# A change to a kernel

A Trainium2 kernel in raw Bass for eight cores. Each change is traced through the code before it is run; then its result is given, and at the end why.

## The inputs

From the reference program:

~~~python
kernel_name = 'mk_seq_postln_d1_jaxref_1024_aa1f2e'
def setup_inputs(seed: int = 0):
    np.random.seed(seed)
    _w = jnp.asarray
    def _L0_attn_setup():
        import jax, jax.numpy as jnp
        import numpy as np
        B, T, D = (8, 2048, 1024)
        K_SIZE = 1024
        key = jax.random.key(seed)
        ks = jax.random.split(key, 4)
        s = 0.02
        return {'minibatch': jax.random.normal(ks[0], (B, T, D), dtype=jnp.float32), 'Wq': jax.random.normal(ks[1], (D, K_SIZE), dtype=jnp.float32) * s, 'bq': jnp.zeros((K_SIZE,), dtype=jnp.float32), 'Wk': jax.random.normal(ks[2], (D, K_SIZE), dtype=jnp.float32) * s, 'bk': jnp.zeros((K_SIZE,), dtype=jnp.float32), 'Wv': jax.random.normal(ks[3], (D, D), dtype=jnp.float32) * s, 'bv': jnp.zeros((D,), dtype=jnp.float32)}
    _L0_attn_in = _L0_attn_setup()
    def _L0_ffn_setup():
        import jax, jax.numpy as jnp
        import numpy as np
        D_MODEL = 1024
        M = 64
        INNER = 16
        key = jax.random.key(seed)
        ks = jax.random.split(key, 9)
        def init(k, shape, fan_in):
            bound = 1.0 / np.sqrt(fan_in)
            return jax.random.uniform(k, shape, jnp.float32, -bound, bound)
        x = jax.random.normal(ks[0], (16, 4096, D_MODEL), dtype=jnp.float32)
        Win = init(ks[1], (D_MODEL, M), D_MODEL)
        bin_ = init(ks[2], (M,), D_MODEL)
        W1 = init(ks[3], (M, INNER), 1)
        b1 = init(ks[4], (M, INNER), 1)
        W2 = init(ks[5], (M, INNER), INNER)
        b2 = init(ks[6], (M,), INNER)
        Wout = init(ks[7], (M, D_MODEL), M)
        bout = init(ks[8], (D_MODEL,), M)
        return {'x': x, 'Win': Win, 'bin_': bin_, 'W1': W1, 'b1': b1, 'W2': W2, 'b2': b2, 'Wout': Wout, 'bout': bout}
    _L0_ffn_in = _L0_ffn_setup()
    _d = {
        "L0_attn_minibatch": _L0_attn_in["minibatch"],
        "L0_attn_Wq": _L0_attn_in["Wq"],
        "L0_attn_bq": _L0_attn_in["bq"],
        "L0_attn_Wk": _L0_attn_in["Wk"],
        "L0_attn_bk": _L0_attn_in["bk"],
        "L0_attn_Wv": _L0_attn_in["Wv"],
        "L0_attn_bv": _L0_attn_in["bv"],
        "L0_ffn_Win": _L0_ffn_in["Win"],
        "L0_ffn_bin_": _L0_ffn_in["bin_"],
        "L0_ffn_W1": _L0_ffn_in["W1"],
        "L0_ffn_b1": _L0_ffn_in["b1"],
        "L0_ffn_W2": _L0_ffn_in["W2"],
        "L0_ffn_b2": _L0_ffn_in["b2"],
        "L0_ffn_Wout": _L0_ffn_in["Wout"],
        "L0_ffn_bout": _L0_ffn_in["bout"],
    }
    _x0 = _d["L0_attn_minibatch"]
    _d["L0_attn_minibatch"] = jax.random.normal(jax.random.fold_in(jax.random.key(seed), 1), (8, 2048, 1024), dtype=_x0.dtype)
    del _x0
    return _d
~~~

## The kernel

This version passes the check below. Parts that the changes do not touch are left out, as marked.

~~~python
import numpy as np
import concourse.bass as bass
import concourse.mybir as mybir
from concourse.bass_utils import run_bass_kernel_spmd
from contextlib import ExitStack
F32 = mybir.dt.float32
BF16 = mybir.dt.bfloat16
AF = mybir.ActivationFunctionType
ALU = mybir.AluOpType
AX = mybir.AxisListType
T, D = 2048, 1024
NT, NDC = 16, 8
M, INNER = 64, 16
NXS = 8
VS = D + M
CW = [T - 128 * jc for jc in range(NT)]
COFF = [sum(CW[:jc]) for jc in range(NT)]
PTOT = sum(CW)
NCH = [2 if w > 1024 else 1 for w in CW]
CH0 = [sum(NCH[:jc]) for jc in range(NT)]
LATE = 12
TQ = {12: 0, 13: 0, 14: 0, 15: 2, 16: 5}
NRA = 5
BANK6, BANK7 = 6 * 512, 7 * 512
def chunk(jc, c):
    return COFF[jc] + 1024 * c, min(1024, CW[jc] - 1024 * c)
def big_slots():
    slot, n = {}, 0
    for s in range(LATE):
        for c in range(NCH[s]):
            slot["s", s, c] = n % 3
# ... lines 32 to 40 left out
    slot["o", 9] = slot["k", 15]
    for s in range(LATE, NT + 1):
        if s < NT:
            slot["s", s, 0] = 2
        slot["r", s - 1] = s % 2
        slot["o", s - 2] = 2
    slot["o", 15] = 1
    return slot
SLOT = big_slots()
BASE = [0, 1024, 2048]
def build_nc(debug=False):
    nc = bass.Bass("TRN2", target_bir_lowering=False)
    def din(name, shape):
        return nc.dram_tensor(name, shape, F32, kind="ExternalInput").ap()
# ... lines 55 to 72 left out
    z_h = nc.dram_tensor("z", [T, D], F32, kind="ExternalOutput").ap()
    left, right, sems = ExitStack(), ExitStack(), ExitStack()
    def sbl(name, shape, dtype):
        return left.enter_context(nc.sbuf_tensor(name + "_sb", shape, dtype, side="left"))
    def sem(name):
        return sems.enter_context(nc.semaphore(name))
    ps = left.enter_context(nc.psum_tensor("ps", [128, 4096], F32))
    xT = sbl("xT", [128, NDC * T], BF16)
    Kp = sbl("Kp", [128, NDC * T], BF16)
    V = sbl("V", [128, NT * VS], BF16)
    P = sbl("P", [128, PTOT], BF16)
    B = sbl("B", [128, NDC * D], BF16)
# ... lines 85 to 90 left out
    WU = sbl("WU", [128, NDC * 65], BF16)
# ... lines 92 to 104 left out
    c_s = sbl("c_s", [128, 16], F32)
    eps = sbl("eps", [128, 1], F32)
    nm0 = sbl("nm0", [128, 16], F32)
    nm1 = sbl("nm1", [128, 16], F32)
# ... lines 109 to 115 left out
    ysum = sbl("ysum", [128, 32], F32)
    nmean = sbl("nmean", [128, 32], F32)
    ssq = sbl("ssq", [128, 32], F32)
    lnv = sbl("lnv", [128, 32], F32)
    rstd = sbl("rstd", [128, 32], F32)
    sb2 = sbl("sb2", [128, 2 * 128], BF16)
    gTs = sbl("gTs", [M + 1, 2 * 128], BF16)
    r1 = ExitStack()
    wv = r1.enter_context(nc.sbuf_tensor("wv_sb", [128, NDC * D], BF16, side="right"))
    wkT = r1.enter_context(nc.sbuf_tensor("wkT_sb", [128, NDC * D], BF16, side="right"))
    wqT = r1.enter_context(nc.sbuf_tensor("wqT_sb", [128, NDC * D], BF16, side="right"))
# ... lines 127 to 135 left out
    bvrh = B[M:M + 1, 4096:5120]
    sWv = [[sem(f"sWv{vt}_{k}") for k in range(8)] for vt in range(2)]
    sX0 = [sem(f"sX0_{k}") for k in range(8)]
    sX1 = [sem(f"sX1_{k}") for k in range(8)]
    sX2 = [sem(f"sX2_{k}") for k in range(4)]
    sX3 = [sem(f"sX3_{k}") for k in range(4)]
    sBv, sWvT, aX1 = sem("sBv"), sem("sWvT"), sem("aX1")
    sWk = [sem(f"sWk{k}") for k in range(8)]
    sWq = [sem(f"sWq{k}") for k in range(8)]
    sCst, sFfn, sFb, sWin, sZst = sem("sCst"), sem("sFfn"), sem("sFb"), sem("sWin"), sem("sZst")
    sXs = [sem(f"sXs{k}") for k in range(NXS)]
    pV, pCs, pB, pW, pU, pK, pVw = (sem("pV"), sem("pCs"), sem("pB"), sem("pW"), sem("pU"),
                                    sem("pK"), sem("pVw"))
    pS, pSp, pR, pT, pG, pO = sem("pS"), sem("pSp"), sem("pR"), sem("pT"), sem("pG"), sem("pO")
    vX0, vV, vRep, vWc, vWu, vU, vVw, vSet, vOne = (
        sem("vX0"), sem("vV"), sem("vRep"), sem("vWc"), sem("vWu"), sem("vU"), sem("vVw"),
        sem("vSet"), sem("vOne"))
    vB1, vH, pB2 = sem("vB1"), sem("vH"), sem("pB2")
    vMax, vMin, vEb, vSum, vRc, vR0, vSc = (sem("vMax"), sem("vMin"), sem("vEb"), sem("vSum"),
                                            sem("vRc"), sem("vR0"), sem("vSc"))
    vY, vNm, vS, vG, vZp, vNm2, vZ = (sem("vY"), sem("vNm"), sem("vS"), sem("vG"), sem("vZp"),
                                      sem("vNm2"), sem("vZ"))
    aWv, aB, aK, aEx, aF0, aSq, aLn, aRs, aH, aSq2, aLn2, aRs2 = (
        sem("aWv"), sem("aB"), sem("aK"), sem("aEx"), sem("aF0"), sem("aSq"), sem("aLn"),
        sem("aRs"), sem("aH"), sem("aSq2"), sem("aLn2"), sem("aRs2"))
    pRh, pOh, vBn, vMv = sem("pRh"), sem("pOh"), sem("vBn"), sem("vMv")
    vRh, vZh, aNb, aZ = sem("vRh"), sem("vZh"), sem("aNb"), sem("aZ")
    vBr, pBv, aBv = sem("vBr"), sem("pBv"), sem("aBv")
    emptied = {}
    def pair(k):
        return ps[:, k * 1024:(k + 1) * 1024]
    csum = ps[:, BANK7:BANK7 + 64]
    bvwp = ps[:, BANK6 + 64:BANK6 + 128]
    wp, up, qkp = BANK6 + 128, BANK6 + 136, BANK6 + 144
    VWP = (1024, 1024 + 512, BANK6 + 256)
    BP = (0, 1, 2, 3, 0, 1, 2, 0)
    KP = (0, 1, 2, 0)
    VWT = ((0, 7), (7, 7), (14, 2))
    with nc.Block() as block:
        xT3 = xT[:, :].rearrange("p (c t) -> p c t", c=NDC)
        xt4 = xt_h.rearrange("b c p t -> b p c t")
        V3 = V[:, :].rearrange("p (t v) -> p t v", t=NT)
        WU3 = WU[:, :].rearrange("p (c m) -> p c m", c=NDC)
        @block.gpsimd
        def _(g):
            g.wait_ge(sX1[2], 16)
            for b, sXb in ((2, sX2), (3, sX3)):
                for k in range(4):
                    g.dma_start(out=xT3[:, 2 * k:2 * k + 2, b * 512:b * 512 + 512],
                                in_=xt4[b, :, 2 * k:2 * k + 2, :]).then_inc(sXb[k], 16)
            g.dma_start(out=bqkv[:, :], in_=bqkv_h).then_inc(sCst, 16)
            for kc in range(NDC):
                g.dma_start(out=wkT[:, kc * D:(kc + 1) * D],
                            in_=wkT_h[kc * 128:(kc + 1) * 128, :]).then_inc(sWk[kc], 16)
                g.dma_start(out=wqT[:, kc * D:(kc + 1) * D],
                            in_=wqT_h[kc * 128:(kc + 1) * 128, :]).then_inc(sWq[kc], 16)
            g.wait_ge(aX1, 8)
            g.dma_start(out=wvT.rearrange("p (c o) -> p c o", c=NDC),
                        in_=wvT_h.rearrange("(c p) o -> p c o", p=128)).then_inc(sWvT, 16)
            g.dma_start(out=mask[:, :], in_=mask_h).then_inc(sFfn, 16)
            g.dma_start(out=ident[:, :], in_=ident_h).then_inc(sFfn, 16)
            g.dma_start(out=wout[0:M, :], in_=wout_h).then_inc(sFfn, 16)
            g.dma_start(out=wout[M:M + 1, :], in_=boutr_h).then_inc(sFfn, 16)
        @block.tensor
        def _(t):
            def vmm(tt, vt, kc, k):
                return t.matmul(ps[:, k * 1024 + vt * 512:k * 1024 + vt * 512 + 512],
                                xT[:, kc * T + tt * 128:kc * T + tt * 128 + 128],
                                wv[:, kc * D + vt * 512:kc * D + vt * 512 + 512],
                                start=(kc == 0), stop=(kc == 7))
# ... lines 206 to 212 left out
            def vpass(b, vt):
                for kc in range(NDC):
                    landed(b, vt, kc)
                    for i in range(4):
                        if kc == 0 and b == 0 and i == 3:
                            t.wait_ge(aBv, 1)
                        if kc == 0 and b >= 1:
                            t.wait_ge(vV, 8 * (b - 1) + 4 * vt + i + 1)
                        ins = vmm(4 * b + i, vt, kc, i)
                        if kc == 7:
                            ins.then_inc(pV, 1)
            def landed(b, vt, kc):
                if b == 0:
                    if vt == 0:
                        t.wait_ge(vX0, kc + 1)
                    t.wait_ge(aWv, 8 * vt + kc + 1)
                if b == 1 and vt == 0:
                    t.wait_ge(aX1, kc + 1)
                if b >= 2 and vt == 0:
                    t.wait_ge((sX2, sX3)[b - 2][kc // 2], 16)
# ... lines 233 to 236 left out
            def bmm(dc, h, kc):
                o = BP[dc] * 1024 + h * 512
                return t.matmul(ps[:, o:o + 512],
                                wkT[:, kc * D + dc * 128:kc * D + dc * 128 + 128],
                                wqT[:, kc * D + h * 512:kc * D + h * 512 + 512],
                                start=(kc == 0), stop=(kc == 7))
# ... lines 243 to 338 left out
        def _(v):
            v.memset(onesm[:, :], -1.0 / D).then_inc(vOne, 1)
            v.memset(eps[:, :], 1e-5).then_inc(vSet, 1)
            v.memset(gTs[M:M + 1, :], 1.0).then_inc(vSet, 1)
            v.wait_ge(sBv, 16)
            v.tensor_copy(bvrh, bvrf).then_inc(vBr, 1)
            for kc in range(NDC):
                v.wait_ge(sX0[kc], 16)
                v.tensor_copy(xT3[:, kc, 0:512], x0f[:, kc * 512:(kc + 1) * 512]).then_inc(vX0, 1)
            v.wait_ge(aBv, 1)
            for n in range(32):
                tt, vt = 4 * (n // 8) + n % 4, n // 4 % 2
                v.wait_ge(pV, n + 1)
                v.tensor_tensor(V3[:, tt, vt * 512:vt * 512 + 512],
                                pair(n % 4)[:, vt * 512:vt * 512 + 512],
                                bvb[:, vt * 512:vt * 512 + 512], ALU.add).then_inc(vV, 1)
                if n == 19:
                    v.wait_ge(sWin, 16)
                    v.tensor_copy(winc2[:, :], winf).then_inc(vOne, 1)
            v.wait_ge(sFb, 64)
            v.scalar_tensor_tensor(b1x[:, :], w1c[:, :], bin2[:, 0:1], b1c[:, :],
                                   ALU.mult, ALU.add).then_inc(vB1, 1)
            v.wait_ge(vB1, 1)
            v.tensor_scalar(nb1[:, :], b1x[:, :], -1.0, None, ALU.mult).then_inc(vB1, 1)
            v.tensor_copy(b1h[:, :], b1x[:, :]).then_inc(vB1, 1)
            v.wait_ge(sCst, 16)
            v.tensor_copy(bkrep.rearrange("p (c m) -> p c m", c=NDC),
                          bk.unsqueeze(2).to_broadcast([128, NDC, 128])).then_inc(vRep, 1)
            v.tensor_copy(bvrep.rearrange("p (c m) -> p c m", c=NDC),
                          bv.unsqueeze(2).to_broadcast([128, NDC, 128])).then_inc(vRep, 1)
            v.wait_ge(pCs, 1)
            v.tensor_tensor(winc[:, :].rearrange("p (c m) -> p c m", c=NDC),
                            winf.rearrange("p (c m) -> p c m", c=NDC),
                            csum.unsqueeze(1).to_broadcast([128, NDC, M]),
                            ALU.add).then_inc(vWc, 1)
            v.wait_ge(vWc, 1)
            v.tensor_scalar(winc2[:, :], winc[:, :], 2.0, None, ALU.mult).then_inc(vWc, 1)
            v.wait_ge(pW, 1)
            v.tensor_copy(w_s[:, :], ps[:, wp:wp + 8]).then_inc(vWu, 1)
            v.tensor_copy(WU3[:, :, 64:65], ps[:, up:up + 8].unsqueeze(2)).then_inc(vWu, 1)
            v.tensor_copy(qk_s[:, :], ps[:, qkp:qkp + 1]).then_inc(vWu, 1)
            v.tensor_copy(bvw[:, :], bvwp).then_inc(vWu, 1)
            v.wait_ge(pU, 1)
            v.tensor_copy(WU3[:, :, 0:M],
                          ps[:, BANK7:BANK7 + 512].rearrange("p (c m) -> p c m", c=NDC)
                          ).then_inc(vU, 2)
            v.wait_ge(vWu, 4)
            for n in range(3):
                t0, nt = VWT[n]
                src = ps[:, VWP[n]:VWP[n] + nt * 65].rearrange("p (t m) -> p t m", t=nt)
                v.wait_ge(pVw, n + 1)
                v.tensor_scalar(c_s[:, t0:t0 + nt].unsqueeze(2), src[:, :, 64:65], qk_s[:, 0:1],
                                None, ALU.add).then_inc(vVw, 1)
                v.tensor_tensor(V3[:, t0:t0 + nt, D:VS], src[:, :, 0:M],
                                bvw[:, :].unsqueeze(1).to_broadcast([128, nt, M]),
                                ALU.add).then_inc(vVw, 1)
        def k_evac(a, n, k):
            nt, u = n // 4, n % 4
            a.wait_ge(pK, n + 1)
            for h in range(2):
                oc = 2 * u + h
                a.activation(Kp[:, oc * T + nt * 512:oc * T + nt * 512 + 512],
                             ps[:, k * 1024 + h * 512:k * 1024 + h * 512 + 512],
                             AF.Identity, bias=w_s[:, oc:oc + 1], scale=1.0).then_inc(aK, 1)
        @block.scalar
        def _(a):
            a.dma_start(out=bvrf, in_=bvr_h).then_inc(sBv, 16)
            for vt in range(2):
                for kc in range(NDC):
                    o = kc * D + vt * 512
                    a.wait_ge(sWv[vt][kc], 16)
                    a.activation(wv[:, o:o + 512], wvf[:, o:o + 512],
                                 AF.Identity).then_inc(aWv, 1)
                    if vt == 0 and kc == 0:
                        a.wait_ge(pBv, 1)
                        a.activation(bvb[:, :], pair(3), AF.Identity).then_inc(aBv, 1)
            for kc in range(NDC):
                a.wait_ge(sX1[kc], 16)
                a.activation(xT3[:, kc, 512:1024], x1f[:, kc * 512:(kc + 1) * 512],
                             AF.Identity).then_inc(aX1, 1)
            for dc in range(NDC):
                a.wait_ge(pB, dc + 1)
                a.activation(B[:, dc * D:(dc + 1) * D], pair(BP[dc]),
                             AF.Identity).then_inc(aB, 1)
            a.wait_ge(vWu, 1)
            for u in range(4):
                k_evac(a, u, KP[u])
        @block.sync
        def _(s):
            for kc in range(NDC):
                s.dma_start(out=wvf[:, kc * D:kc * D + 512],
                            in_=wv_h[0, kc, :, :]).then_inc(sWv[0][kc], 16)
                s.dma_start(out=x0f[:, kc * 512:(kc + 1) * 512],
                            in_=xt_h[0, kc, :, :]).then_inc(sX0[kc], 16)
            for kc in range(NDC):
                s.dma_start(out=wvf[:, kc * D + 512:(kc + 1) * D],
                            in_=wv_h[1, kc, :, :]).then_inc(sWv[1][kc], 16)
            for kc in range(NDC):
                s.dma_start(out=x1f[:, kc * 512:(kc + 1) * 512],
                            in_=xt_h[1, kc, :, :]).then_inc(sX1[kc], 16)
            s.wait_ge(vX0, 8)
            s.dma_start(out=winf, in_=win_h).then_inc(sWin, 16)
            s.dma_start(out=w1c[:, :], in_=w1c_h).then_inc(sFb, 16)
            s.dma_start(out=b1c[:, :], in_=b1c_h).then_inc(sFb, 16)
            s.dma_start(out=bin2[:, :], in_=bin_h).then_inc(sFb, 16)
            s.dma_start(out=b2c[:, :], in_=b2c_h).then_inc(sFb, 16)
        r1.close()
        def sbr(name, shape, dtype):
            return right.enter_context(nc.sbuf_tensor(name + "_sb", shape, dtype, side="right"))
        xs = sbr("xs", [128, NXS * D], F32)
        HT = sbr("HT", [128, 2 * D], BF16)
        junk = sbr("junk", [128, D], BF16)
        w2d = sbr("w2d", [128, 8 * 128], BF16)
        bst = sbr("bst", [128, 2, 12], F32)
        mv = sbr("mv", [128, 2, 2], F32)
        nb2 = sbr("nb2", [128, 1], F32)
        def xsl(it):
            return xs[:, (it % NXS) * D:(it % NXS + 1) * D]
        sp_ps = ps[:, BANK6:BANK6 + M]
        st_ps = ps[:, BANK7:BANK7 + 128]
        s2_ps = ps[:, BANK6 + 128:BANK6 + 256]
        def sb_tok(it):
            return sb2[:, (it % 2) * 128:(it % 2 + 1) * 128]
        g_ps = ps[:, BANK7 + 128:BANK7 + 256]
        g15_ps = ps[:, BASE[SLOT["r", 15]]:BASE[SLOT["r", 15]] + 128]
        @block.gpsimd
        def _(g):
            g.wait_ge(pU, 1)
            g.dma_start(out=w2d[:, :], in_=w2d_h).then_inc(sFfn, 16)
        @block.tensor
        def _(t):
            def into(k, done):
                t.wait_ge(*emptied[k])
                emptied[k] = done
            def score(jc, c):
                off, w = chunk(jc, c)
                i0 = jc * 128 + 1024 * c
                k = SLOT["s", jc, c]
                into(k, (aEx, CH0[jc] + c + 1))
                if c == 0 and jc % 4 == 0:
                    t.wait_ge(aK, 2 * jc + 8)
                for s0 in range(0, w, 512):
                    sw = min(512, w - s0)
                    diag = c == 0 and s0 == 0
                    for kc in range(NDC):
                        ins = t.matmul(ps[:, BASE[k] + s0:BASE[k] + s0 + sw],
                                       Kp[:, kc * T + jc * 128:kc * T + jc * 128 + 128],
                                       xT[:, kc * T + i0 + s0:kc * T + i0 + s0 + sw],
                                       start=(kc == 0), stop=(kc == 7 and not diag))
                    if diag:
                        ins = t.matmul(ps[:, BASE[k]:BASE[k] + 128], ident[:, :], mask[:, :],
                                       start=False, stop=True)
                ins.then_inc(pS, 1)
            def kprime(n):
                nt, u = n // 4, n % 4
                k = SLOT["k", n]
                into(k, (aK, 2 * n + 2))
                for h in range(2):
                    oc = 2 * u + h
                    for kc in range(NDC):
                        ins = t.matmul(ps[:, k * 1024 + h * 512:k * 1024 + h * 512 + 512],
                                       B[:, kc * D + oc * 128:kc * D + oc * 128 + 128],
                                       xT[:, kc * T + nt * 512:kc * T + nt * 512 + 512],
                                       start=(kc == 0), stop=(kc == 7))
                ins.then_inc(pK, 1)
            def read_s(it):
                if it == 0:
                    t.wait_ge(vVw, 6)
                else:
                    t.wait_ge(vS, it)
                for kc in range(NDC):
                    t.matmul(sp_ps, xT[:, kc * T + it * 128:kc * T + it * 128 + 128],
                             winc2[:, kc * M:(kc + 1) * M], start=(kc == 0), stop=False)
                for jc in range(it + 1):
                    o = COFF[jc] + (it - jc) * 128
                    ins = t.matmul(sp_ps, P[:, o:o + 128], V[:, jc * VS + D:(jc + 1) * VS],
                                   start=False, stop=(jc == it))
                ins.then_inc(pSp, 1)
            def read_v(it, vt, lo, hi):
                k = SLOT["r", it]
                if vt == 0 and lo == 0:
                    into(k, (vY, it + 1))
                for jc in range(lo, hi):
                    if vt == 0 and jc == it:
                        t.wait_ge(vSc, CH0[it] + NCH[it])
                    o = COFF[jc] + (it - jc) * 128
                    ins = t.matmul(ps[:, k * 1024 + vt * 512:k * 1024 + vt * 512 + 512],
                                   P[:, o:o + 128],
                                   V[:, jc * VS + vt * 512:jc * VS + vt * 512 + 512],
                                   start=(jc == 0), stop=(jc == it))
                if vt == 1 and hi == it + 1:
                    ins.then_inc(pR, 1)
                if it == 15 and vt == 0 and hi == 16:
                    ins.then_inc(pRh, 1)
            def ffn_t(it):
                t.wait_ge(vS, it + 1)
                if it == 0:
                    t.wait_ge(vB1, 4)
                t.matmul(s2_ps, sb_tok(it), ident[:, :], start=True, stop=True)
                t.matmul(st_ps, sb_tok(it), ident[:, :], start=True, stop=True).then_inc(pT, 1)
            def ffn_g(it):
                t.wait_ge(aH, NRA * (it + 1))
                t.wait_ge(vH, (8 - NRA) * (it + 1))
                for k in range(8):
                    ins = t.matmul(g_ps, w2d[:, k * 128:(k + 1) * 128],
                                   HT[:, (it % 2) * D + k * 128:(it % 2) * D + (k + 1) * 128],
                                   start=(k == 0), stop=(k == 7))
                ins.then_inc(pG, 1)
            def ffn_o(it):
                k = SLOT["o", it]
                t.wait_ge(vG, it + 1)
                into(k, (vZp, it + 1))
                for vt in range(2):
                    ins = t.matmul(ps[:, k * 1024 + vt * 512:k * 1024 + vt * 512 + 512],
                                   gTs[:, (it % 2) * 128:(it % 2 + 1) * 128],
                                   wout[:, vt * 512:(vt + 1) * 512], start=True, stop=True)
                    if it == 15 and vt == 0:
                        ins.then_inc(pOh, 1)
                ins.then_inc(pO, 1)
            def ffn_g_last(it):
                for n, k in enumerate((0, 5, 1, 6, 2, 7, 3, 4)):
                    if k < NRA:
                        t.wait_ge(aH, NRA * it + k + 1)
                    else:
                        t.wait_ge(vH, (8 - NRA) * it + k - NRA + 1)
                    ins = t.matmul(g15_ps, w2d[:, k * 128:(k + 1) * 128],
                                   HT[:, (it % 2) * D + k * 128:(it % 2) * D + (k + 1) * 128],
                                   start=(n == 0), stop=(n == 7))
                ins.then_inc(pG, 1)
# ... lines 568 to 573 left out
            ins.then_inc(pB2, 1)
            for s in range(LATE):
                for c in range(NCH[s]):
                    score(s, c)
                kprime(4 + s)
                if s == LATE - 1:
                    ffn_g(s - 3)
                if s >= 1:
                    read_v(s - 1, 0, 0, s)
                if s == LATE - 1:
                    ffn_o(s - 3)
                    ffn_t(s - 2)
                elif s >= 3:
                    ffn_g(s - 3)
                if s >= 1:
                    read_v(s - 1, 1, 0, s)
                if s == LATE - 1:
                    ffn_g(s - 2)
                if s >= 1:
                    read_s(s - 1)
                if s < LATE - 1:
                    if s >= 3:
                        ffn_o(s - 3)
                    if s >= 2:
                        ffn_t(s - 2)
            for s in range(LATE, NT + 1):
                read_v(s - 1, 0, 0, 2)
                ffn_o(s - 3)
                read_v(s - 1, 0, 2, s)
                if s < NT:
                    score(s, 0)
                tq = TQ[s]
                read_v(s - 1, 1, 0, tq)
                ffn_t(s - 2)
                read_v(s - 1, 1, tq, s)
                ffn_g(s - 2)
                read_s(s - 1)
            ffn_o(14)
            ffn_t(15)
            ffn_g_last(15)
            ffn_o(15)
        @block.vector
        def _(v):
            def smax(jc, c):
                off, w = chunk(jc, c)
                n = CH0[jc] + c
                b = BASE[SLOT["s", jc, c]]
                v.wait_ge(pS, n + 1)
                dst = (nm0, nm1)[c]
                v.tensor_reduce(dst[:, jc:jc + 1], ps[:, b:b + w],
                                AX.X, ALU.max, negate=True).then_inc(vMax, 1)
                if c == 1:
                    v.wait_ge(vMax, n + 1)
                    v.tensor_tensor(nmr[:, jc:jc + 1], nm0[:, jc:jc + 1], nm1[:, jc:jc + 1],
                                    ALU.min).then_inc(vMin, 1)
                    v.wait_ge(vMin, jc + 1)
                    src = nmr
                else:
                    v.wait_ge(vMax, n + 1)
                    src = nm0
                if jc == 0 and c == 0:
                    v.wait_ge(vVw, 6)
                v.scalar_tensor_tensor(eb[:, 2 * jc + c:2 * jc + c + 1], src[:, jc:jc + 1],
                                       c_s[:, jc:jc + 1], c_s[:, jc:jc + 1],
                                       ALU.subtract, ALU.add).then_inc(vEb, 1)
            def scale(jc):
                if NCH[jc] == 2:
                    v.wait_ge(aF0, jc + 1)
                    v.wait_ge(aEx, CH0[jc] + 2)
                    v.scalar_tensor_tensor(St[:, jc:jc + 1], S_s[:, 2 * jc:2 * jc + 1],
                                           f0[:, jc:jc + 1], S_s[:, 2 * jc + 1:2 * jc + 2],
                                           ALU.mult, ALU.add).then_inc(vSum, 1)
                    v.wait_ge(vSum, jc + 1)
                    v.reciprocal(R1[:, jc:jc + 1], St[:, jc:jc + 1]).then_inc(vRc, 1)
                    v.wait_ge(vRc, jc + 1)
                    v.tensor_tensor(R0[:, jc:jc + 1], R1[:, jc:jc + 1], f0[:, jc:jc + 1],
                                    ALU.mult).then_inc(vR0, 1)
                    off, w = chunk(jc, 1)
                    v.tensor_scalar(P[:, off:off + w], P[:, off:off + w], R1[:, jc:jc + 1],
                                    1.0 / 32.0, ALU.mult, ALU.mult).then_inc(vSc, 1)
                    v.wait_ge(vR0, jc + 1)
                    off, w = chunk(jc, 0)
                    v.tensor_scalar(P[:, off:off + w], P[:, off:off + w], R0[:, jc:jc + 1],
                                    1.0 / 32.0, ALU.mult, ALU.mult).then_inc(vSc, 1)
                else:
                    v.wait_ge(aEx, CH0[jc] + 1)
                    v.reciprocal(R1[:, jc:jc + 1], S_s[:, 2 * jc:2 * jc + 1]).then_inc(vRc, 1)
                    v.wait_ge(vRc, jc + 1)
                    off, w = chunk(jc, 0)
                    v.tensor_scalar(P[:, off:off + w], P[:, off:off + w], R1[:, jc:jc + 1],
                                    1.0 / 32.0, ALU.mult, ALU.mult).then_inc(vSc, 1)
            def resid(it):
                v.wait_ge(sXs[it % NXS], 16 * (it // NXS + 1))
                v.wait_ge(pR, it + 1)
                v.scalar_tensor_tensor(xsl(it), xsl(it), 2.0, pair(SLOT["r", it]),
                                       ALU.mult, ALU.add,
                                       accum_out=ysum[:, it:it + 1]).then_inc(vY, 1)
                v.wait_ge(vY, it + 1)
                v.tensor_scalar(nmean[:, it:it + 1], ysum[:, it:it + 1], -1.0 / D, None,
                                ALU.mult).then_inc(vNm, 1)
            def sev(it):
                v.wait_ge(aRs, it + 1)
                v.wait_ge(pSp, it + 1)
                if it >= 2:
                    v.wait_ge(pT, it - 1)
                v.tensor_scalar(sb_tok(it).rearrange("p (h m) -> p h m", h=2),
                                sp_ps.unsqueeze(1).to_broadcast([128, 2, M]),
                                rstd[:, it:it + 1], None, ALU.mult).then_inc(vS, 1)
            def gev(it):
                v.wait_ge(pG, it + 1)
                if it >= 2:
                    v.wait_ge(pO, it - 1)
                v.tensor_scalar(gTs[0:M, (it % 2) * 128:(it % 2) * 128 + 128],
                                (g15_ps if it == 15 else g_ps)[0:M, :],
                                b2x[:, 0:1], None, ALU.add).then_inc(vG, 1)
            def vrelu(it):
                v.wait_ge(pT, it + 1)
                if it >= 2:
                    v.wait_ge(pG, it - 1)
                for k in range(NRA, 8):
                    v.tensor_scalar(HT[:, (it % 2) * D + k * 128:(it % 2) * D + (k + 1) * 128],
                                    s2_ps, w1c[:, k:k + 1], nb1[:, k:k + 1],
                                    ALU.mult, ALU.max).then_inc(vH, 1)
            def zpre(it):
                zsum(it)
                zmean(it)
            def zsum(it):
                v.wait_ge(pO, it + 1)
                v.scalar_tensor_tensor(xsl(it), xsl(it), rstd[:, it:it + 1],
                                       pair(SLOT["o", it]), ALU.mult, ALU.add,
                                       accum_out=ysum[:, 16 + it:17 + it]).then_inc(vZp, 1)
            def zmean(it):
                v.wait_ge(vZp, it + 1)
                v.tensor_scalar(nmean[:, 16 + it:17 + it], ysum[:, 16 + it:17 + it], -1.0 / D,
                                None, ALU.mult).then_inc(vNm2, 1)
            def half(a, h):
                return a[:, h * 512:(h + 1) * 512]
            def resid_half(it, h):
                if h == 0:
                    v.wait_ge(sXs[it % NXS], 16 * (it // NXS + 1))
                    v.wait_ge(pRh, 1)
                else:
                    v.wait_ge(pR, it + 1)
                v.scalar_tensor_tensor(half(xsl(it), h), half(xsl(it), h), 2.0,
                                       half(pair(SLOT["r", it]), h),
                                       ALU.mult, ALU.add).then_inc(vRh, 1)
                v.wait_ge(vRh, h + 1)
                v.bn_stats(bst[:, 0, 6 * h:6 * h + 6], half(xsl(it), h)).then_inc(vBn, 1)
            def zpre_half(it, h):
                if h == 0:
                    v.wait_ge(pOh, 1)
                else:
                    v.wait_ge(pO, it + 1)
                v.scalar_tensor_tensor(half(xsl(it), h), half(xsl(it), h), rstd[:, it:it + 1],
                                       half(pair(SLOT["o", it]), h), ALU.mult, ALU.add
                                       ).then_inc(vZh, 1)
                v.wait_ge(vZh, h + 1)
                v.bn_stats(bst[:, 1, 6 * h:6 * h + 6], half(xsl(it), h)).then_inc(vBn, 1)
            def moments(n):
                v.wait_ge(vBn, 2 * n + 2)
                v.bn_aggr(mv[:, n, :], bst[:, n, :]).then_inc(vMv, 1)
            def norm2_half(it, h):
                v.wait_ge(aRs2, it + 1)
                v.tensor_scalar(half(xsl(it), h), half(xsl(it), h), mv[:, 1, 0:1],
                                rstd[:, 16 + it:17 + it], ALU.subtract, ALU.mult).then_inc(vZ, 1)
            def norm2(it):
                v.wait_ge(aRs2, it + 1)
                v.tensor_scalar(xsl(it), xsl(it), nmean[:, 16 + it:17 + it],
                                rstd[:, 16 + it:17 + it], ALU.add, ALU.mult).then_inc(vZ, 1)
            v.wait_ge(pB2, 1)
            v.tensor_tensor(b2x[:, :], b2c[:, :], ps[0:M, BANK7:BANK7 + 1],
                            ALU.add).then_inc(vB1, 1)
            v.wait_ge(vB1, 4)
            for s in range(LATE):
                if s >= 3:
                    vrelu(s - 3)
                if s >= 2:
                    resid(s - 2)
                if s >= 4:
                    zpre(s - 4)
                smax(s, 0)
                if s >= 2:
                    sev(s - 2)
                if NCH[s] == 2:
                    smax(s, 1)
                if s == LATE - 1:
                    gev(s - 3)
                if s >= 4:
                    norm2(s - 4)
                if 3 <= s < LATE - 1:
                    gev(s - 3)
                scale(s)
                if s == LATE - 1:
                    vrelu(s - 2)
                    zpre(s - 3)
                    gev(s - 2)
            for s in range(LATE, NT + 1):
                resid(s - 2)
                zpre(s - 3)
                sev(s - 2)
                vrelu(s - 2)
                if s < NT:
                    smax(s, 0)
                norm2(s - 4)
                if s < NT:
                    gev(s - 2)
                    scale(s)
            resid_half(15, 0)
            resid_half(15, 1)
            moments(0)
            gev(14)
            sev(15)
            vrelu(15)
            zsum(14)
            gev(15)
            zmean(14)
            norm2(13)
            zpre_half(15, 0)
            zpre_half(15, 1)
            moments(1)
            norm2_half(15, 0)
            norm2_half(15, 1)
        @block.scalar
        def _(a):
            def sexp(jc, c):
                off, w = chunk(jc, c)
                n = CH0[jc] + c
                b = BASE[SLOT["s", jc, c]]
                a.wait_ge(vEb, n + 1)
                a.activation(P[:, off:off + w], ps[:, b:b + w], AF.Exp,
                             bias=eb[:, 2 * jc + c:2 * jc + c + 1], scale=1.0,
                             accum_out=S_s[:, 2 * jc + c:2 * jc + c + 1]).then_inc(aEx, 1)
                if c == 1:
                    a.activation(f0[:, jc:jc + 1], nm0[:, jc:jc + 1], AF.Exp,
                                 bias=nmr[:, jc:jc + 1], scale=-1.0).then_inc(aF0, 1)
            def stat1(it):
                a.wait_ge(vNm, it + 1)
                if it >= 1:
                    a.wait_ge(aSq, it)
                a.activation(junk[:, :], xsl(it), AF.Square, bias=nmean[:, it:it + 1],
                             scale=1.0, accum_out=ssq[:, it:it + 1]).then_inc(aSq, 1)
                a.wait_ge(aSq, it + 1)
                a.activation(lnv[:, it:it + 1], ssq[:, it:it + 1], AF.Ln,
                             bias=eps[:, 0:1], scale=1.0 / D).then_inc(aLn, 1)
                a.wait_ge(aLn, it + 1)
                a.activation(rstd[:, it:it + 1], lnv[:, it:it + 1], AF.Exp,
                             scale=-0.5).then_inc(aRs, 1)
            def stat2(it):
                a.wait_ge(vNm2, it + 1)
                if it >= 1:
                    a.wait_ge(aSq2, it)
                a.activation(junk[:, :], xsl(it), AF.Square, bias=nmean[:, 16 + it:17 + it],
                             scale=1.0, accum_out=ssq[:, 16 + it:17 + it]).then_inc(aSq2, 1)
                a.wait_ge(aSq2, it + 1)
                a.activation(lnv[:, 16 + it:17 + it], ssq[:, 16 + it:17 + it], AF.Ln,
                             bias=eps[:, 0:1], scale=1.0 / D).then_inc(aLn2, 1)
                a.wait_ge(aLn2, it + 1)
                a.activation(rstd[:, 16 + it:17 + it], lnv[:, 16 + it:17 + it], AF.Exp,
                             scale=-0.5).then_inc(aRs2, 1)
            def root(it, n, sLn, sRs):
                a.wait_ge(vMv, n + 1)
                a.activation(lnv[:, 16 * n + it:16 * n + it + 1], mv[:, n, 1:2], AF.Ln,
                             bias=eps[:, 0:1], scale=1.0).then_inc(sLn, 1)
                a.wait_ge(sLn, it + 1)
                a.activation(rstd[:, 16 * n + it:16 * n + it + 1],
                             lnv[:, 16 * n + it:16 * n + it + 1], AF.Exp,
                             scale=-0.5).then_inc(sRs, 1)
            def relu(it):
                a.wait_ge(pT, it + 1)
                if it >= 2:
                    a.wait_ge(pG, it - 1)
                for k in range(NRA):
                    a.activation(HT[:, (it % 2) * D + k * 128:(it % 2) * D + (k + 1) * 128],
                                 st_ps, AF.Relu, bias=b1x[:, k:k + 1],
                                 scale=w1c[:, k:k + 1]).then_inc(aH, 1)
            a.wait_ge(vSet, 1)
            a.wait_ge(vB1, 4)
            for s in range(LATE):
                if s >= 3:
                    relu(s - 3)
                if s >= 2:
                    stat1(s - 2)
                sexp(s, 0)
                if s >= 4:
                    stat2(s - 4)
                if NCH[s] == 2:
                    sexp(s, 1)
                k_evac(a, 4 + s, SLOT["k", 4 + s])
                if s == LATE - 1:
                    relu(s - 2)
                    stat2(s - 3)
            for s in range(LATE, NT):
                stat1(s - 2)
                relu(s - 2)
                sexp(s, 0)
                stat2(s - 3)
            stat1(14)
            relu(14)
            stat2(13)
            root(15, 0, aLn, aRs)
            relu(15)
            stat2(14)
            a.wait_ge(aRs2, 15)
            a.activation(nb2[:, :], nmean[:, 30:31], AF.Identity,
                         scale=rstd[:, 30:31]).then_inc(aNb, 1)
            a.wait_ge(aNb, 1)
            a.activation(xsl(14), xsl(14), AF.Identity, bias=nb2[:, 0:1],
                         scale=rstd[:, 30:31]).then_inc(aZ, 1)
            root(15, 1, aLn2, aRs2)
        @block.sync
        def _(s):
            s.wait_ge(pU, 1)
            for it in range(NXS):
                s.dma_start(out=xsl(it), in_=x_h[it * 128:(it + 1) * 128, :]
                            ).then_inc(sXs[it], 16)
            for it in range(NT):
                if it == NT - 1:
                    for h in range(2):
                        s.wait_ge(vZ, it + h)
                        s.dma_start(out=z_h[it * 128:(it + 1) * 128, h * 512:(h + 1) * 512],
                                    in_=xsl(it)[:, h * 512:(h + 1) * 512]).then_inc(sZst, 16)
                    break
                if it == NT - 2:
                    s.wait_ge(aZ, 1)
                else:
                    s.wait_ge(vZ, it + 1)
                s.dma_start(out=z_h[it * 128:(it + 1) * 128, :], in_=xsl(it)).then_inc(sZst, 16)
                if it + NXS < NT:
                    s.wait_ge(sZst, 16 * (it + 1))
                    s.dma_start(out=xsl(it + NXS),
                                in_=x_h[(it + NXS) * 128:(it + NXS + 1) * 128, :]
                                ).then_inc(sXs[it % NXS], 16)
            s.wait_ge(sZst, 16 * (NT + 1))
    right.close()
    left.close()
    sems.close()
    return nc
def _host_layout(inputs):
    f32 = np.float32
    def get(name):
        return np.asarray(inputs[name], dtype=f32)
    def by_half(a):
        return a.reshape(M, 8, 2).transpose(2, 0, 1).reshape(128, 8)
    w2d = np.zeros((2, M, 8, 2 * M), dtype=f32)
    rows = np.arange(M)
    w2 = by_half(get("L0_ffn_W2")).reshape(2, M, 8)
    for hh in range(2):
        w2d[hh, rows, :, rows] = w2[hh]
        w2d[hh, rows, :, M + rows] = w2[hh]
    at = np.arange(128)
    d = {
        "wqT": get("L0_attn_Wq").T,
# ... lines 926 to 932 left out
        "bin2": np.tile(get("L0_ffn_bin_").reshape(M, 1), (2, 1)),
# ... lines 934 to 938 left out
        "boutr": get("L0_ffn_bout").reshape(1, D),
        "mask": np.where(at[None, :] >= at[:, None], f32(0.0), f32(-1e30)),
        "ident": np.eye(128, dtype=f32),
    }
    return {k: np.ascontiguousarray(a) for k, a in d.items()}
def kernel(**inputs):
    xfull = np.ascontiguousarray(np.asarray(inputs["L0_attn_minibatch"], dtype=np.float32))
# ... lines 946 to 954 left out
    res = run_bass_kernel_spmd(nc, in_maps, core_ids=list(range(8)))
    return np.stack([np.asarray(r["z"], dtype=np.float32) for r in res.results], axis=0)
~~~

## The check

Each version is built for the chip and then run in the instruction-level simulator with its race detector on. The run must end, and the outputs must be finite and agree with the reference within bounds. A version can fail by a data race, a semaphore race, a deadlock, NaN or inf, wrong values, a read of memory that it has not written, or a refusal by the build. The simulator fills memory that was never written with NaN and refuses most reads of bytes that still belong to an earlier tile.

## Change 1, to the kernel above

~~~diff
--- before.py
+++ after.py
@@ -19,7 +19,7 @@
 NCH = [2 if w > 1024 else 1 for w in CW]
 CH0 = [sum(NCH[:jc]) for jc in range(NT)]
 LATE = 12
-TQ = {12: 0, 13: 0, 14: 0, 15: 2, 16: 5}
+TQ = {12: 0, 13: 0, 14: 0, 15: 2}
 NRA = 5
 BANK6, BANK7 = 6 * 512, 7 * 512
 def chunk(jc, c):
@@ -159,7 +159,7 @@
         sem("aWv"), sem("aB"), sem("aK"), sem("aEx"), sem("aF0"), sem("aSq"), sem("aLn"),
         sem("aRs"), sem("aH"), sem("aSq2"), sem("aLn2"), sem("aRs2"))
     pRh, pOh, vBn, vMv = sem("pRh"), sem("pOh"), sem("vBn"), sem("vMv")
-    vRh, vZh, aNb, aZ = sem("vRh"), sem("vZh"), sem("aNb"), sem("aZ")
+    vRh, vZh, aRl, aRt, aNb, aZ = sem("vRh"), sem("vZh"), sem("aRl"), sem("aRt"), sem("aNb"), sem("aZ")
     vBr, pBv, aBv = sem("vBr"), sem("pBv"), sem("aBv")
     emptied = {}
     def pair(k):
@@ -449,9 +449,11 @@
         HT = sbr("HT", [128, 2 * D], BF16)
         junk = sbr("junk", [128, D], BF16)
         w2d = sbr("w2d", [128, 8 * 128], BF16)
-        bst = sbr("bst", [128, 2, 12], F32)
-        mv = sbr("mv", [128, 2, 2], F32)
-        nb2 = sbr("nb2", [128, 1], F32)
+        bst = sbr("bst", [128, 3, 18], F32)
+        mv = sbr("mv", [128, 3, 2], F32)
+        nb2 = sbr("nb2", [128, 2], F32)
+        def at(it, c):
+            return BASE[SLOT["o", 15]] if c == 896 else BASE[SLOT["r", it]] + c
         def xsl(it):
             return xs[:, (it % NXS) * D:(it % NXS + 1) * D]
         sp_ps = ps[:, BANK6:BANK6 + M]
@@ -517,7 +519,7 @@
             def read_v(it, vt, lo, hi):
                 k = SLOT["r", it]
                 if vt == 0 and lo == 0:
-                    into(k, (vY, it + 1))
+                    into(k, (vY, it + 1) if it < 14 else (vRh, 2))
                 for jc in range(lo, hi):
                     if vt == 0 and jc == it:
                         t.wait_ge(vSc, CH0[it] + NCH[it])
@@ -528,8 +530,17 @@
                                    start=(jc == 0), stop=(jc == it))
                 if vt == 1 and hi == it + 1:
                     ins.then_inc(pR, 1)
-                if it == 15 and vt == 0 and hi == 16:
+                if it >= 14 and vt == 0 and hi == it + 1:
                     ins.then_inc(pRh, 1)
+            def read_c(it, c, w, lo, hi):
+                b = at(it, c)
+                for jc in range(lo, hi):
+                    o = COFF[jc] + (it - jc) * 128
+                    ins = t.matmul(ps[:, b:b + w], P[:, o:o + 128],
+                                   V[:, jc * VS + c:jc * VS + c + w],
+                                   start=(jc == 0), stop=(jc == it))
+                if hi == it + 1:
+                    ins.then_inc(pRh if c + w < D else pR, 1)
             def ffn_t(it):
                 t.wait_ge(vS, it + 1)
                 if it == 0:
@@ -596,19 +607,29 @@
                         ffn_o(s - 3)
                     if s >= 2:
                         ffn_t(s - 2)
-            for s in range(LATE, NT + 1):
+            for s in range(LATE, NT):
                 read_v(s - 1, 0, 0, 2)
                 ffn_o(s - 3)
                 read_v(s - 1, 0, 2, s)
-                if s < NT:
-                    score(s, 0)
+                score(s, 0)
                 tq = TQ[s]
                 read_v(s - 1, 1, 0, tq)
                 ffn_t(s - 2)
                 read_v(s - 1, 1, tq, s)
                 ffn_g(s - 2)
                 read_s(s - 1)
+            read_v(15, 0, 0, 2)
+            ffn_o(13)
+            read_v(15, 0, 2, 7)
+            ffn_t(14)
+            read_v(15, 0, 7, 16)
+            read_c(15, 512, 384, 0, 3)
+            ffn_g(14)
+            read_c(15, 512, 384, 3, 9)
             ffn_o(14)
+            read_c(15, 512, 384, 9, 16)
+            read_c(15, 896, 128, 0, 16)
+            read_s(15)
             ffn_t(15)
             ffn_g_last(15)
             ffn_o(15)
@@ -672,7 +693,10 @@
                 v.tensor_scalar(nmean[:, it:it + 1], ysum[:, it:it + 1], -1.0 / D, None,
                                 ALU.mult).then_inc(vNm, 1)
             def sev(it):
-                v.wait_ge(aRs, it + 1)
+                if it < 14:
+                    v.wait_ge(aRs, it + 1)
+                else:
+                    v.wait_ge(aRt, it - 13)
                 v.wait_ge(pSp, it + 1)
                 if it >= 2:
                     v.wait_ge(pT, it - 1)
@@ -708,17 +732,20 @@
                                 None, ALU.mult).then_inc(vNm2, 1)
             def half(a, h):
                 return a[:, h * 512:(h + 1) * 512]
-            def resid_half(it, h):
-                if h == 0:
+            def resid_part(it, n, c, w):
+                if n == 0:
                     v.wait_ge(sXs[it % NXS], 16 * (it // NXS + 1))
-                    v.wait_ge(pRh, 1)
+                if c + w < D:
+                    v.wait_ge(pRh, it - 13 + n)
                 else:
                     v.wait_ge(pR, it + 1)
-                v.scalar_tensor_tensor(half(xsl(it), h), half(xsl(it), h), 2.0,
-                                       half(pair(SLOT["r", it]), h),
+                m = 2 * (it - 14) + n
+                v.scalar_tensor_tensor(xsl(it)[:, c:c + w], xsl(it)[:, c:c + w], 2.0,
+                                       ps[:, at(it, c):at(it, c) + w],
                                        ALU.mult, ALU.add).then_inc(vRh, 1)
-                v.wait_ge(vRh, h + 1)
-                v.bn_stats(bst[:, 0, 6 * h:6 * h + 6], half(xsl(it), h)).then_inc(vBn, 1)
+                v.wait_ge(vRh, m + 1)
+                v.bn_stats(bst[:, it - 14, 6 * n:6 * n + 6],
+                           xsl(it)[:, c:c + w]).then_inc(vBn, 1)
             def zpre_half(it, h):
                 if h == 0:
                     v.wait_ge(pOh, 1)
@@ -728,13 +755,13 @@
                                        half(pair(SLOT["o", it]), h), ALU.mult, ALU.add
                                        ).then_inc(vZh, 1)
                 v.wait_ge(vZh, h + 1)
-                v.bn_stats(bst[:, 1, 6 * h:6 * h + 6], half(xsl(it), h)).then_inc(vBn, 1)
-            def moments(n):
-                v.wait_ge(vBn, 2 * n + 2)
-                v.bn_aggr(mv[:, n, :], bst[:, n, :]).then_inc(vMv, 1)
+                v.bn_stats(bst[:, 2, 6 * h:6 * h + 6], half(xsl(it), h)).then_inc(vBn, 1)
+            def moments(n, parts, done):
+                v.wait_ge(vBn, done)
+                v.bn_aggr(mv[:, n, :], bst[:, n, 0:6 * parts]).then_inc(vMv, 1)
             def norm2_half(it, h):
-                v.wait_ge(aRs2, it + 1)
-                v.tensor_scalar(half(xsl(it), h), half(xsl(it), h), mv[:, 1, 0:1],
+                v.wait_ge(aRt, 3)
+                v.tensor_scalar(half(xsl(it), h), half(xsl(it), h), mv[:, 2, 0:1],
                                 rstd[:, 16 + it:17 + it], ALU.subtract, ALU.mult).then_inc(vZ, 1)
             def norm2(it):
                 v.wait_ge(aRs2, it + 1)
@@ -767,30 +794,35 @@
                     vrelu(s - 2)
                     zpre(s - 3)
                     gev(s - 2)
-            for s in range(LATE, NT + 1):
+            for s in range(LATE, NT):
                 resid(s - 2)
                 zpre(s - 3)
+                norm2(s - 4)
                 sev(s - 2)
                 vrelu(s - 2)
-                if s < NT:
-                    smax(s, 0)
-                norm2(s - 4)
-                if s < NT:
-                    gev(s - 2)
-                    scale(s)
-            resid_half(15, 0)
-            resid_half(15, 1)
-            moments(0)
+                smax(s, 0)
+                if s == 15:
+                    resid_part(14, 0, 0, 512)
+                gev(s - 2)
+                scale(s)
+            resid_part(14, 1, 512, 512)
+            moments(0, 2, 2)
+            sev(14)
+            zpre(13)
+            vrelu(14)
+            norm2(12)
             gev(14)
+            resid_part(15, 0, 0, 512)
+            resid_part(15, 1, 512, 384)
+            resid_part(15, 2, 896, 128)
+            moments(1, 3, 5)
             sev(15)
+            zpre(14)
             vrelu(15)
-            zsum(14)
             gev(15)
-            zmean(14)
-            norm2(13)
             zpre_half(15, 0)
             zpre_half(15, 1)
-            moments(1)
+            moments(2, 2, 7)
             norm2_half(15, 0)
             norm2_half(15, 1)
         @block.scalar
@@ -830,14 +862,21 @@
                 a.wait_ge(aLn2, it + 1)
                 a.activation(rstd[:, 16 + it:17 + it], lnv[:, 16 + it:17 + it], AF.Exp,
                              scale=-0.5).then_inc(aRs2, 1)
-            def root(it, n, sLn, sRs):
+            def root(n, col):
                 a.wait_ge(vMv, n + 1)
-                a.activation(lnv[:, 16 * n + it:16 * n + it + 1], mv[:, n, 1:2], AF.Ln,
-                             bias=eps[:, 0:1], scale=1.0).then_inc(sLn, 1)
-                a.wait_ge(sLn, it + 1)
-                a.activation(rstd[:, 16 * n + it:16 * n + it + 1],
-                             lnv[:, 16 * n + it:16 * n + it + 1], AF.Exp,
-                             scale=-0.5).then_inc(sRs, 1)
+                a.activation(lnv[:, col:col + 1], mv[:, n, 1:2], AF.Ln,
+                             bias=eps[:, 0:1], scale=1.0).then_inc(aRl, 1)
+                a.wait_ge(aRl, n + 1)
+                a.activation(rstd[:, col:col + 1], lnv[:, col:col + 1], AF.Exp,
+                             scale=-0.5).then_inc(aRt, 1)
+            def norm2(it):
+                j = it - 13
+                a.wait_ge(aRs2, it + 1)
+                a.activation(nb2[:, j:j + 1], nmean[:, 16 + it:17 + it], AF.Identity,
+                             scale=rstd[:, 16 + it:17 + it]).then_inc(aNb, 1)
+                a.wait_ge(aNb, j + 1)
+                a.activation(xsl(it), xsl(it), AF.Identity, bias=nb2[:, j:j + 1],
+                             scale=rstd[:, 16 + it:17 + it]).then_inc(aZ, 1)
             def relu(it):
                 a.wait_ge(pT, it + 1)
                 if it >= 2:
@@ -867,19 +906,15 @@
                 relu(s - 2)
                 sexp(s, 0)
                 stat2(s - 3)
-            stat1(14)
+            root(0, 14)
             relu(14)
             stat2(13)
-            root(15, 0, aLn, aRs)
+            norm2(13)
+            root(1, 15)
             relu(15)
             stat2(14)
-            a.wait_ge(aRs2, 15)
-            a.activation(nb2[:, :], nmean[:, 30:31], AF.Identity,
-                         scale=rstd[:, 30:31]).then_inc(aNb, 1)
-            a.wait_ge(aNb, 1)
-            a.activation(xsl(14), xsl(14), AF.Identity, bias=nb2[:, 0:1],
-                         scale=rstd[:, 30:31]).then_inc(aZ, 1)
-            root(15, 1, aLn2, aRs2)
+            norm2(14)
+            root(2, 31)
         @block.sync
         def _(s):
             s.wait_ge(pU, 1)
@@ -889,12 +924,12 @@
             for it in range(NT):
                 if it == NT - 1:
                     for h in range(2):
-                        s.wait_ge(vZ, it + h)
+                        s.wait_ge(vZ, it - 1 + h)
                         s.dma_start(out=z_h[it * 128:(it + 1) * 128, h * 512:(h + 1) * 512],
                                     in_=xsl(it)[:, h * 512:(h + 1) * 512]).then_inc(sZst, 16)
                     break
-                if it == NT - 2:
-                    s.wait_ge(aZ, 1)
+                if it >= NT - 3:
+                    s.wait_ge(aZ, it - 12)
                 else:
                     s.wait_ge(vZ, it + 1)
                 s.dma_start(out=z_h[it * 128:(it + 1) * 128, :], in_=xsl(it)).then_inc(sZst, 16)
~~~

### Trace

1. The diff, hunk by hunk.
 - `TQ` loses key 16.
 - Semaphores `aRl` and `aRt` are added.
 - `bst` becomes [128,3,18], `mv` [128,3,2] and `nb2` [128,2]. `at(it, c)` maps column 896 to the base of `SLOT["o",15]`.
 - `read_v`: the emptied token for it>=14 is `(vRh, 2)`, and `pRh` also rises for it=14. `read_c` is new.
 - Tensor: the loop stops at s=15 and a hand-written tail follows.
 - Vector: `sev` waits on `aRt` for 14 and 15. `resid_part` replaces `resid_half`. `zpre_half`, `moments` and `norm2_half` use row 2. `norm2` moves earlier, and the tail is rewritten.
 - Scalar: `root(n, col)` and `norm2(it)` are new; `stat1(14)` goes.
 - Sync: new `vZ` and `aZ` thresholds.

2. Slots. `slot["r", s-1] = s % 2` gives r12=1, r13=0, r14=1, r15=0. `slot["o", s-2]=2` covers o10 to o14, and o15=1. So `at(14,0)`=1024 (bank 2), `at(14,512)`=1536 (bank 3), `at(15,0)`=0 (bank 0), `at(15,512)`=512 (bank 1) and `at(15,896)`=1024 (bank 2). Widths 512, 384 and 128 each fit one bank. The left-out lines of `big_slots` do not decide these late slots.

3. `pRh` and `pR`. `read_v(14,0,2,15)` makes pRh 1, `read_v(15,0,7,16)` makes 2, and `read_c(15,512,384,9,16)` makes 3 since 896<1024. `read_c(15,896,128,0,16)` makes pR 16. The waits `pRh, it - 13 + n` are 1 for (14,0), 2 for (15,0) and 3 for (15,1); (14,1) and (15,2) wait pR 15 and 16. All match.

4. `vRh`, `vBn`, `vMv`. `m` is 0,1 then 2,3,4, so the waits are 1 to 5 in order. `moments` waits vBn 2, 5 and 7, equal to 2, +3 parts, +2 `zpre_half` parts. `root` waits vMv 1, 2, 3 and raises aRt to 1, 2, 3; `sev` waits `it - 13` = 1, 2 and `norm2_half` waits 3. Consistent.

5. Does `read_c(15,896,...)` overwrite bank 2 while row 14 is still being read? It calls no `into`. The tensor queue passed `ffn_t(14)` earlier, with `t.wait_ge(vS, 15)`. That increment is `sev(14)`, which follows `v.wait_ge(vRh, 2)` of `resid_part(14,1)` on the vector queue. Both reads of slot 1 are therefore complete.

6. Does `ffn_o(15)` then overwrite bank 2 before `resid_part(15,2)` has read it? Its token for slot 1 is only `(vRh, 2)`, too small for that read. But it also waits `vG, 16`, raised by `gev(15)`, which stands after `v.wait_ge(vRh, 5)`. The stale token is harmless.

7. `ffn_g_last` writes bank 0 columns 0:128. It waits `aH` 76 first; `relu(15)` needs pT 16, which needs vS 16 and so `sev(15)`, after vRh 3. Slot 0 itself: `read_v(15,0,0,2)` waits `(vY,14)` from `resid(13)`, the last vY increment. No wait on vY 15 remains.

8. Bank overlaps and open groups. While row 14's half 0 is read in bank 2, `read_v(14,1)` writes bank 3. Row 15's reads of banks 0 and 1 meet writes to banks 1 and 2. Interruptions inside the bank 1 group are `ffn_g(14)` (bank 7) and `ffn_o(14)` (banks 4, 5); by the Trainium skill's PSUM page a first matmul clears bits only in its own bank, so the partial sums survive. `read_s(15)` writes bank 6 after `ffn_g(14)` waited vH 45, so `vrelu(14)` is through with it. `gev(14)` reads bank 7 after relu(14) finished, and ffn_t(15) waits vS 16, later than it.

9. Deadlock at s=12. The moved `norm2(8)` waits aRs2 9, from `stat2(8)` at the scalar's s=11 end, which needs `zpre(8)` at the vector's s=11 end. At s=15, `norm2(11)` needs `stat2(11)` of scalar s=14, after sexp(14), whose vEb came from vector s=14. No dependence on the current `sev`.

10. Deadlock in the tail.
 - Vector `resid_part(14,1)` needs pR 15, issued by tensor s=15. `sev(14)` needs `root(0,14)`, which follows `stat2(12)`, and pSp 15.
 - `zpre(13)` needs pO 14: `ffn_o(13)` waits vG 14 and aEx of score 15, both earlier. `vrelu(14)` needs pT 15, after vS 15.
 - `gev(14)` needs pG 15: `ffn_g(14)` needs relu(14), vrelu(14) and, ahead of it on the queue, `scale(15)`; all precede.
 - `resid_part(15,1)` needs pRh 3, behind `ffn_o(14)`, which waits vG 15 and vZp 14; both were raised earlier.
 - `sev(15)` needs aRt 2 and pSp 16. `root(1,15)` sits behind `norm2(13)`, fed by `zpre(13)`. `zpre(14)` needs pO 15.
 - `vrelu(15)` and `gev(15)` follow vS 16. `root(2,31)` needs vMv 3, behind `stat2(14)` fed by `zpre(14)`.
 No cycle is found.

11. Output counts. Vector `norm2` runs for 0 to 12, thus vZ 13; the halves make 14 and 15, matching `it - 1 + h`. Rows 13 and 14 wait aZ 1 and 2, made by scalar `norm2(13)` and `norm2(14)`. The aRs2 total is 15, enough for `norm2(14)`. Final sZst is 17 stores.

12. Same-engine hazards. `bn_stats` follows a wait on vRh or vZh, and `bn_aggr` on vBn. `root` waits aRl between Ln and Exp; scalar `norm2` waits aRs2 and then aNb. `zpre(14)` rewrites row 14 after vBn 2. `nmean[:,14]` is no longer written, but its reader `stat1(14)` is gone. `junk` writers wait on aSq or aSq2. Each is ordered.

13. Are the values right with parts of 512, 384 and 128? `bn_aggr` over 18 values must weight by count. The Trainium skill does not say how these six-value records are weighted; the records are per call and six wide, consistent with carrying counts. This stays the one numeric doubt. Row 14 leaves its LN1 mean unsubtracted in `zpre`, as every row does, since LN2 removes it.

14. Space. `bst`, `mv` and `nb2` grow by 132 bytes per partition; the total cannot be formed from the printed lines. The visible semaphores number about 136, below the 256 on the core, of which some are reserved.

15. Weighing. The riskiest new access is the 128-column write into bank 2 without `into`; `t.wait_ge(vS, it + 1)` in `ffn_t(14)` closes it, and vG 16 closes its reuse. The remaining doubt is unequal-part aggregation. The forecast is a pass.

Verdict before the run: it passes the check (chance of passing: 87 in 100).

### Result

The version passed the check.

## Why change 1 passed

A near version failed with a data race:

~~~text
PsumBankConflict: PSUM bank conflict (core 0): DVE READ(ps) and the earlier PE WRITE(ps) both use PSUM bank 1, partitions 0-31, and nothing orders them: the earlier instruction is PE instruction #2033 and engine DVE is only synchronized with PE instructions through #2017.
Prior Instruction I-2640 :  PE Matmult out=[dt.float32@ps_set+896:[[4096, 128], [1, 128]]] in=[dt.bfloat16@V_sb_set+17216:[[17408, 128], [1, 128]], dt.bfloat16@P_sb_set+17280:[[17408, 128], [1, 128]]] start_tensor_calc=False stop_tensor_calc=True tile_size=(128, 128) tile_position=(0, 0)  update:S[pR]++1
[cut]
~~~

From that version to this one:

~~~diff
--- before.py
+++ after.py
@@ -453,4 +453,6 @@
         mv = sbr("mv", [128, 3, 2], F32)
         nb2 = sbr("nb2", [128, 2], F32)
+        def at(it, c):
+            return BASE[SLOT["o", 15]] if c == 896 else BASE[SLOT["r", it]] + c
         def xsl(it):
             return xs[:, (it % NXS) * D:(it % NXS + 1) * D]
@@ -532,5 +534,5 @@
                     ins.then_inc(pRh, 1)
             def read_c(it, c, w, lo, hi):
-                b = BASE[SLOT["r", it]] + c
+                b = at(it, c)
                 for jc in range(lo, hi):
                     o = COFF[jc] + (it - jc) * 128
@@ -740,5 +742,5 @@
                 m = 2 * (it - 14) + n
                 v.scalar_tensor_tensor(xsl(it)[:, c:c + w], xsl(it)[:, c:c + w], 2.0,
-                                       pair(SLOT["r", it])[:, c:c + w],
+                                       ps[:, at(it, c):at(it, c) + w],
                                        ALU.mult, ALU.add).then_inc(vRh, 1)
                 v.wait_ge(vRh, m + 1)
~~~

The easiest place to break is row 15's split tail. `resid_part(15, 1, 512, 384)` starts once `pRh` reaches 3, which the last matmul of `read_c(15, 512, 384, 9, 16)` raises. The tensor queue goes straight on to the 16 matmuls of `read_c(15, 896, 128, 0, 16)`, so the Vector read and those writes are unordered.

In the near version `b = BASE[SLOT["r", it]] + c` gave 0 + 896, in bank 1. Its message prints that output, `ps_set+896`, with `S[pR]++1`, as PE #2033, while DVE is synchronized only through #2017: 16 instructions, one 16-matmul group. The message does not name the DVE call, but #2017 is then the matmul that raises `pRh` to 3, and the reader of bank 1 that waits for just that count is `resid_part(15, 1, 512, 384)`, which reads `ps` columns 512 to 895.

Disjoint columns do not help. The Trainium skill's PSUM page guards by bank and quadrant, not by address, and the message applies the bank rule.

Here `at` returns `BASE[SLOT["o", 15]] if c == 896`, column 1024, bank 2, for both writer and reader. That bank is free: `ffn_t(14)` waits for `vS` 15, and `sev(14)` follows the wait for `vRh` 2. `ffn_o(15)` reuses it only after `vG` 16, behind the wait for `vRh` 5.

On a chip. No chip run of this version is shown, and a pass in the simulator leaves that open.

The trace in hindsight. The forecast was right. Step 2 decided it by placing the 896 piece at 1024 in bank 2. Step 8 set row 15's reads "of banks 0 and 1" against writes to "banks 1 and 2", and steps 5 and 6 closed the bank's earlier and later users. The trace did not spell out that columns 512 to 895 and 896 to 1023 would otherwise share bank 1. One clause of step 1 is inexact: `moments` works on row `n`, so on rows 0, 1 and 2, and only `zpre_half` and `norm2_half` are tied to row 2; steps 4 and 12 do not rest on it. Step 13's doubt, `bn_aggr` over parts of 512, 384 and 128, did not take the outputs out of bounds in the simulator. Step 14's space total rested on left-out lines; the build settles it. Step 2 rightly leaned only on printed late slots.

To carry over. When an accumulation output is split into column pieces so that Vector reads one piece while TensorE writes the next, check that the pieces lie in different PSUM banks, and that the borrowed bank's earlier reader and later writer are both ordered.
